# A change to a kernel

A Trainium2 kernel in raw Bass. Each change is traced through the code before it is run; then its result is given, and at the end why.

## The inputs

From the reference program:

~~~python
kernel_name = 'mk_prb_d1_jaxref_r4_ea2a1b'
~~~

The reference program's inputs, by name, type and shape:

~~~text
L0_attn_u: float32 [1, 2048, 1024]
L0_attn_Lambda_ri: float32 [64, 2]
L0_attn_p_ri: float32 [64, 2]
L0_attn_q_ri: float32 [64, 2]
L0_attn_Vc_ri: float32 [64, 64, 2]
L0_attn_Ct_ri: float32 [1, 64, 2]
L0_attn_Bp: float32 [64, 1]
L0_attn_D: float32 [1]
L0_attn_log_step: float32 [1]
L0_ffn_gate_Wq: int32 [2752, 512]
L0_ffn_up_Wq: int32 [2752, 512]
L0_ffn_down_Wq: int32 [1024, 1376]
L0_ffn_gate_scale: float32 [2752, 16]
L0_ffn_gate_zero: float32 [2752, 16]
L0_ffn_up_scale: float32 [2752, 16]
L0_ffn_up_zero: float32 [2752, 16]
L0_ffn_down_scale: float32 [1024, 43]
L0_ffn_down_zero: float32 [1024, 43]
~~~

## The kernel

This version passes the check below. Parts that the changes do not touch are left out, as marked.

~~~python
import numpy as np
import concourse.bass as bass
from concourse import mybir
from contextlib import ExitStack
S, H, I, NS = 2048, 1024, 2752, 64
P = 128
SB = 512
GROUP = 64
NG = 10
NT = 21
TAIL = 96
TB = 64
KH = 4
KC = 11
NU = 44
L = H
M8 = L // P
EPS = 1e-5
XS_LOG = 8
XS, WS, HS = 2.0 ** XS_LOG, 2.0 ** 10, 2.0 ** -2
A11, A12, S2, S1, S3, S4, A22 = range(7)
B11, B21, T2, T1, T3, B22, T4 = range(7)
BANK = (0, 1, 0, 2, 0, 2, 0)
OPENS = (True, True, False, True, False, False, False)
TURN = (0, 3, 2, 1, 4, 5, 6)
TURN_POS = {j: i for i, j in enumerate(TURN)}
W_ORDER = (B11, B21, B22, T1, T3, T2, T4)
D_ORDER = (B11, B21, B22, T1, T4, T3, T2)
W_POS = {j: i for i, j in enumerate(W_ORDER)}
D_POS = {j: i for i, j in enumerate(D_ORDER)}
T_ORDER = (T1, T3, T2, T4)
T_POS = {j: i for i, j in enumerate(T_ORDER)}
E_ORDER = (A11, S3)
L_ORDER = (A12, A22, S1, S2, S4)
E_POS = {j: i for i, j in enumerate(E_ORDER)}
L_POS = {j: i for i, j in enumerate(L_ORDER)}
H_PLACE = {A11: (0, 0), S3: (0, 0), S2: (0, 0), S1: (0, 1), A12: (1, 0), S4: (1, 0), A22: (1, 1)}
W_PLACE = {B11: (0, 0), T1: (0, 0), B21: (0, 1), T4: (0, 1), T3: (1, 0), B22: (1, 1), T2: (1, 1)}
def unit(t, p):
    if t < 2:
        return 2 * p + t
    if t == 20:
        return 43 if p else 40
    if t == 21:
        return 41 + p
    return 4 * (t // 2) + 2 * (t % 2) + p
def products_before(n):
    return 7 * n if n <= 41 else 7 * 41 + 2 * (n - 41) + (5 if n > 43 else 0)
def full(n):
    return n if n <= 40 else 41
def full_before(n):
    return n - 1 if n <= 40 else 40
PHASE_A = products_before(NU)
def split_step(n, i):
    return 2 * (n - 3) + i
def half_steps(t):
    if t % 7 == 5:
        return [(t // 7 + 1, 0)] if t // 7 + 1 <= NG else []
    if t % 7 == 0:
        return [(t // 7, 1)] if t // 7 <= NG else []
    return []
# ... lines 62 to 76 left out
SLABS = _slabs()
SLAB = {s: m for m, s in enumerate(SLABS)}
NIBBLES = [sum(s[0] != "tail" for s in SLABS[:m + 1]) for m in range(len(SLABS))]
def slab_gate(t):
    return SLAB["gate", t]
def slab_up(t):
    return SLAB["up", t]
def down_slab(g, kh, half):
    return SLAB["down", g, half] if g < NG else SLAB["tail", kh, half]
def slab_arrived(m):
    return sum(64 if s[:2] == ("tail", 0) else 32 for s in SLABS[m % 2:m + 1:2])
def split_place(g, j):
    return 7 * g + D_POS[j]
def sum_place(g, j):
    return 4 * g + T_POS[j]
SPLITS = 7 * (NG + 1)
def conv_pieces(sp_, i):
    if sp_ == 0:
        return [] if i < 3 else [10, 11] if i == 13 else [i - 3]
    return [12 * sp_ + i - 2] if i >= 2 else []
def s4_plus_int4_swiglu(nc, x_d, raw_gate, raw_up, raw_v, raw_down, raw_tail,
# ... lines 98 to 101 left out
    ALU, ACT, AX = mybir.AluOpType, mybir.ActivationFunctionType, mybir.AxisListType
    ctx = ExitStack()
    with ctx:
        def sem(name):
            return ctx.enter_context(nc.semaphore(name))
        BASE, END = 1152, 229344
        ctx.enter_context(nc.sbuf_tensor("arena", [P, (END - BASE) // 4 - 8], f32))
        size = {f32: 4, i32: 4, f16: 2}
        def at(name, shape, dt, place):
            n = size[dt]
            for d in shape[1:]:
                n *= d
            assert place % 32 == 0 and place + n <= END - BASE, (name, place, n)
            return nc.alloc_sbuf_tensor_at(name, shape, dt, offset=BASE + place)
# ... lines 116 to 149 left out
        def small(name, shape, dt=f32):
            n = size[dt]
            for d in shape[1:]:
                n *= d
            t = at(name, shape, dt, place[0])
            place[0] += (n + 31) // 32 * 32
            return t
# ... lines 157 to 183 left out
        px = [ctx.enter_context(nc.psum_tensor(f"px{i}", [P, SB], f32)) for i in range(2)]
        py = [ctx.enter_context(nc.psum_tensor(f"py{i}", [P, SB], f32)) for i in range(2)]
        pz = [ctx.enter_context(nc.psum_tensor(f"pz{i}", [P, SB], f32)) for i in range(2)]
        pv = [ctx.enter_context(nc.psum_tensor(f"pv{i}", [P, SB], f32)) for i in range(2)]
        banks = (px, py, pz)
        kpad = nc.dram_tensor("kpad", [2, P + L // 2], f32, kind="Internal").ap()
        h_d = nc.dram_tensor("h_d", [8, 7, P, KC, 2 * P], f16, kind="Internal").ap()
        w_d = nc.dram_tensor("w_d", [7, P, KC, 2 * SB], f16, kind="Internal").ap()
        xc_d = nc.dram_tensor("xc_d", [2, 2, P, 2, 2, KH, SB], f16, kind="Internal").ap()
# ... lines 193 to 198 left out
        dhi_done, dlo_done, dsum_done = (sem(n) for n in ("dhi_done", "dlo_done", "dsum_done"))
        prod_done, snap_done, u1_done, sil_done, u2_done, hf_done = \
            (sem(n) for n in ("prod_done", "snap_done", "u1_done", "sil_done", "u2_done", "hf_done"))
        ehi_done, elo_done, lhi_done, llo_done, hs3_done, hsum_done, hzero_done = \
            (sem(n) for n in ("ehi_done", "elo_done", "lhi_done", "llo_done", "hs3_done", "hsum_done", "hzero_done"))
# ... lines 204 to 219 left out
        def w_place_of(j):
            mat, kh = W_PLACE[j]
            return wf[:, 0, mat, :, kh * 256:(kh + 1) * 256]
        def w_dest(t, j, part):
            return wo[t % 2][:, j, part, :].rearrange("p (a w) -> p a w", a=2)
        def v_source(j):
            return wf[:, 0, 1, :, 0:256] if j == 2 else wf[:, 0, 0, :, j * 256:(j + 1) * 256]
        def d_place_of(g, j):
            half_, kh = W_PLACE[j]
            return wf[:, 1, half_, kh, :]
        def d_dest(q):
            return ds[q % 3][:, :, :]
        def h_place_of(p, j):
            t, b = H_PLACE[j]
            return hf[p][:, t, b, :].rearrange("p (i s) -> p i s", i=4)
        def x_dest(q, j, part):
            return xo[q // 4][:, j, part, :, (q % 4) * P:(q % 4 + 1) * P]
        def head_bank(n):
            return (pv[0], pv[1], px[1], py[1], pz[1])[n % 5] if n < 28 else pv[n % 2]
        def head_bank_free(n):
            if n < 5:
                return 0
            if n < 28:
                return n - 4
            return max(n - 1, 28 if n < 30 else 0)
        HT = {A11: (0, 0), A12: (0, 1), A22: (1, 1)}
        SUM_ORDER = (S1, S3, S2, S4)
        def x_tiles(q):
            return x_first[q] if q < 4 else x_second[q % 2]
        def x_sum(q, i):
            return sum_first[q % 3][:, i, :] if q < 4 else sum_second[i][:, :]
        def u_views(i, part):
            v = xc[i][:, :, part, :, :].rearrange("p a k s -> p a (k s)")
            return v[:, :, 0:2 * P], v[:, :, 2 * P:4 * P]
        def u_dest(i, part):
            return us[i][:, part, :, :].rearrange("p k s -> p (k s)").rearrange("p (a w) -> p a w", a=2)
        block = ctx.enter_context(nc.Block())
        @block.sync
        def _(sp):
            def load_x(q):
                b = 8 * (q // 4) + q % 4
                if q >= 6:
                    sp.wait_ge(xt_done, 7 * (q - 1))
                s = (0, 1, 2, 3, 4, 5, 4, 5)[q]
                for h in range(2):
                    sp.dma_start(x_tiles(q)[:, h, :], x_d[(b + 4 * h) * P:(b + 4 * h + 1) * P, :]).then_inc(x_in[s], 16)
            def load_slab(m, words, scales):
                slot = m % 2
                if m >= 2:
                    sp.wait_ge(deq_done, m - 1)
                sp.dma_start(raw[:, slot, :], words).then_inc(slab_in[slot], 16)
                sp.dma_start(sz[:, slot, :, :].rearrange("p z w -> p (z w)"),
                             scales[:, None, :].broadcast_to((4, 32, 1024))).then_inc(slab_in[slot], 16)
# ... lines 273 to 298 left out
            def down_step(n, i):
                t = split_step(n, i)
                for g, h in half_steps(t):
                    load(down_slab(g, 0, h) + 2)
                    if g == NG:
                        load(down_slab(g, 1, h) + 2)
                if 1 <= t <= SPLITS:
                    store_w((t - 1) // 7, D_ORDER[(t - 1) % 7])
            def store_h(g, p, j):
                if j in E_POS:
                    sp.wait_ge(elo_done, 2 * (2 * g + p) + E_POS[j] + 1)
                else:
                    sp.wait_ge(llo_done, 5 * (2 * g + p) + L_POS[j] + 1)
                sp.dma_start(h_d[4 * p:4 * p + 4, j, :, g, :].rearrange("i p w -> p i w"),
                             hs[:, j, :, :, :].rearrange("p i a s -> p i (a s)")).then_inc(hs_out[j], 16)
            def store_w(g, j):
                q = split_place(g, j)
                sp.wait_ge(dlo_done, q + 1)
                sp.dma_start(w_d[j, :, g, :], d_dest(q).rearrange("p a w -> p (a w)"))\
                    .then_inc(ds_out[q % 3], 16)
            def store_xc(p, blk, kh, j):
                sp.dma_start(xc_d[p, blk, :, kh, :, :, :].rearrange("p a k s -> p (a k s)"),
                             xo[p][:, j, :, :, :].rearrange("p a k s -> p (a k s)")).then_inc(xc_out, 16)
            def load_angle(n):
                m = n - 8
                if m > 0:
                    sp.wait_ge(resolvent_done, m)
                sp.dma_start(angle[:, :, :], angle_d[m:m + 1].broadcast_to((P, 2, P))).then_inc(angle_in, 16)
# ... lines 327 to 351 left out
            for p in range(2):
                for blk, kh, j in ((0, 0, A11), (0, 1, A12), (1, 0, S1), (1, 1, A22)):
                    store_xc(p, blk, kh, j)
            load(slab_gate(2) + 2)
            down_step(2, 0)
            store_h(0, 0, A11)
            store_h(0, 0, S3)
            down_step(2, 1)
            for j in L_ORDER:
                store_h(0, 0, j)
            load(slab_up(2) + 2)
# ... lines 363 to 366 left out
            for g in range(1, NG):
# ... lines 368 to 371 left out
                if g > 1:
                    for j in (S1, S2, S4):
                        store_h(g - 1, 0, j)
                down_step(n, 0)
                store_h(g - 1, 1, A12)
                store_h(g - 1, 1, A22)
                load(slab_up(2 * g + 1) + 2)
                down_step(n, 1)
                if 2 <= g <= 3:
                    load_angle(4 * g + 1)
                store_h(g - 1, 1, S1)
                down_step(n + 1, 0)
                store_h(g - 1, 1, S2)
                store_h(g, 0, A11)
                down_step(n + 1, 1)
                store_h(g - 1, 1, S4)
                store_h(g, 0, S3)
                if 2 <= g <= 3:
                    load_angle(4 * g + 2)
                load(slab_gate(2 * g + 2) + 2)
                down_step(n + 2, 0)
                store_h(g, 1, A11)
                load(slab_up(2 * g + 2) + 2)
                down_step(n + 2, 1)
                store_h(g, 1, S3)
                if 2 <= g <= 3:
                    load_angle(4 * g + 3)
                down_step(n + 3, 0)
                store_h(g, 0, A12)
                store_h(g, 0, A22)
                down_step(n + 3, 1)
                if g == 1:
                    load_angle(8)
                    sp.wait_ge(kzero_done, 1)
                    for h in range(2):
                        sp.dma_start(kpad[h:h + 1, 0:P], zrow[0:1, :]).then_inc(kpad_out, 16)
                if g == 6:
                    sp.wait_ge(krow_done, 1)
                    sp.dma_start(kpad[:, P:].rearrange("n (b a) -> b n a", b=M8), krow[:, :, :]).then_inc(kpad_out, 16)
            load(slab_gate(21) + 2)
            for j in (S1, S2, S4):
                store_h(NG - 1, 0, j)
            down_step(40, 0)
            store_h(NG - 1, 1, A12)
            store_h(NG - 1, 1, A22)
            down_step(40, 1)
            store_h(NG - 1, 1, S1)
            down_step(41, 0)
            store_h(NG - 1, 1, S2)
            store_h(NG, 0, A11)
            down_step(41, 1)
            store_h(NG - 1, 1, S4)
            store_h(NG, 0, S3)
            def load_wd(j):
                for g in (NG - 2, NG - 1, NG):
                    q = split_place(g, j)
                    sp.wait_ge(ds_out[q % 3], 16 * (q // 3 + 1))
                sp.dma_start(wd[j][:, :, :, :].rearrange("p k a w -> p (k a w)"),
                             w_d[j].rearrange("p k w -> p (k w)")).then_inc(wd_in[j], 16)
            def load_hr(sp_, j, s):
                n = 7 * sp_ + j
                slot = 2 * (n % 2) + s
                if n >= 2:
                    sp.wait_ge(down_done, 2 * (n - 2) + s + 1)
                if sp_ in (0, 2) and s == 0:
                    sp.wait_ge(hs_out[j], 16 * (21 + sp_ // 2))
                sp.dma_start(hr[slot][:, :, :, :].rearrange("p k a s -> p (k a s)"),
                             h_d[2 * sp_ + s, j].rearrange("p k w -> p (k w)")).then_inc(hr_in[slot], 16)
            def load_acc(sp_, s):
                if sp_ > 0:
                    sp.wait_ge(out_done[s], 32 * sp_)
                tile = 8 * (sp_ // 2) + 2 * (sp_ % 2) + s
                for h in range(2):
                    sp.dma_start(acc[s][:, h, :], x_d[(tile + 4 * h) * P:(tile + 4 * h + 1) * P, :])\
                        .then_inc(acc_in[s], 16)
            def load_xc(sp_, s, h):
                n = 4 * sp_ + 2 * s + h
                if n >= 2:
                    sp.wait_ge(conv_done, 3 * (n - 1))
                    sp.wait_ge(u_done, n - 1)
                i = 2 * (sp_ % 2) + s
                sp.dma_start(xc[h][:, :, :, :, :].rearrange("p a b k s -> p (a b k) s"),
                             xc_d[sp_ // 2, h, :, :, :, :, i * P:(i + 1) * P].rearrange("p a b k s -> p (a b k) s"))\
                    .then_inc(xc_in[h], 16)
            def store_out(sp_, s):
                tile = 8 * (sp_ // 2) + 2 * (sp_ % 2) + s
                sp.wait_ge(acc_done, 14 * sp_ + 12 + s + 1)
                sp.wait_ge(conv_added, 12 * sp_ + 6 * s + 6)
                for h in range(2):
                    sp.dma_start(out_d[(tile + 4 * h) * P:(tile + 4 * h + 1) * P, :], acc[s][:, h, :])\
                        .then_inc(out_done[s], 16)
            sp.wait_ge(wlo_done, 7 * 21 + 3)
            load_wd(0)
            store_h(NG, 0, A12)
            store_h(NG, 0, A22)
            sp.wait_ge(prod_done, products_before(42))
            load_hr(0, 0, 0)
            load_hr(0, 0, 1)
            for j in (S1, S2, S4):
                store_h(NG, 0, j)
            sp.dma_start(flip[:, :], flip_d).then_inc(flip_in, 16)
            sp.wait_ge(kpad_out, 48)
            for n in range(2):
                sp.dma_start(kshift[:, n, :], bass.AP(kpad.tensor, n * (P + L // 2) + 1, [[1, P], [1, SB]]))\
                    .then_inc(kshift_in, 16)
            store_h(NG, 1, A12)
            store_h(NG, 1, A22)
            sp.wait_ge(prod_done, PHASE_A)
            load_hr(0, 1, 0)
            load_hr(0, 1, 1)
            sp.wait_ge(hf_done, 88)
            for i in range(3):
                sp.wait_ge(ds_out[i], 16 * ((SPLITS - 1 - i) // 3 + 1))
            load_acc(0, 0)
            load_acc(0, 1)
            sp.wait_ge(xc_out, 16 * 8)
            load_xc(0, 0, 0)
            load_hr(0, 2, 0)
            load_hr(0, 2, 1)
            load_xc(0, 0, 1)
            load_hr(0, 3, 0)
            load_hr(0, 3, 1)
            load_wd(5)
            load_hr(0, 4, 0)
            load_xc(0, 1, 0)
            load_hr(0, 4, 1)
            for j in (A11, S3, S1, S2, S4):
                store_h(NG, 1, j)
            load_hr(0, 5, 0)
            load_hr(0, 5, 1)
            load_xc(0, 1, 1)
            for j in range(7):
                sp.wait_ge(hs_out[j], 16 * 22)
            load_wd(6)
            load_hr(0, 6, 0)
            load_hr(0, 6, 1)
            for sp_ in range(1, 4):
                for j in range(7):
                    if j == 1:
                        store_out(sp_ - 1, 0)
                        load_acc(sp_, 0)
                    load_hr(sp_, j, 0)
                    if j == 0:
                        load_xc(sp_, 0, 0)
                    if j == 4:
                        load_xc(sp_, 1, 0)
                    if j == 1:
                        store_out(sp_ - 1, 1)
                        load_acc(sp_, 1)
                    load_hr(sp_, j, 1)
                    if j == 1:
                        load_xc(sp_, 0, 1)
                    if j == 5:
                        load_xc(sp_, 1, 1)
            store_out(3, 0)
            store_out(3, 1)
            for s in range(2):
                sp.wait_ge(out_done[s], 128)
        @block.gpsimd
        def _(pool):
            pool.memset(below[:, :], -15.0 / 32).then_inc(below_done, 1)
            pool.memset(half[:, :], -0.5).then_inc(pool_order, 1)
            pool.memset(zrow[:, :], 0.0).then_inc(kzero_done, 1)
            pool.memset(sc[:, 7:8], float(np.e)).then_inc(pool_order, 1)
            def x_rstd(q):
                c = slice(2 * q, 2 * q + 2)
                if q == 0:
                    pool.wait_ge(pool_order, 2)
                pool.wait_ge(stat_done, q + 1)
                pool.tensor_tensor(rstd[:, c], vs[:, c], half[:, :], ALU.pow).then_inc(pool_order, 1)
                pool.wait_ge(pool_order, q + 3)
                pool.tensor_tensor(nmr[:, c], negm[:, c], rstd[:, c], ALU.mult).then_inc(rstd_done, 1)
            def x_sums(q):
                pool.wait_ge(xn_done, 2 * q + 2)
                if q == 3:
                    pool.wait_ge(xt_done, 7)
                if q >= 5:
                    pool.wait_ge(xt_done, 7 * q)
                x = x_tiles(q)
                a11, a12, a21, a22 = (x[:, h, c * SB:(c + 1) * SB] for h in range(2) for c in range(2))
                o1, o3, o2, o4 = (x_sum(q, i) for i in range(4))
                pool.tensor_tensor(o1, a21, a22, ALU.add).then_inc(xsum_done, 1)
                pool.tensor_tensor(o3, a11, a21, ALU.subtract).then_inc(xsum_done, 1)
                pool.wait_ge(xsum_done, 4 * q + 2)
                pool.tensor_tensor(o2, a22, o3, ALU.subtract).then_inc(xsum_done, 1)
                pool.wait_ge(xsum_done, 4 * q + 3)
                pool.tensor_tensor(o4, a12, o2, ALU.subtract).then_inc(xsum_done, 1)
            def w_low(t, j):
                pool.wait_ge(whi_done, 7 * t + W_POS[j] + 1)
                pool.tensor_tensor(w_dest(t, j, 1), w_place_of(j), w_dest(t, j, 0), ALU.subtract).then_inc(wlo_done, 1)
            def v_low(j):
                pool.wait_ge(whi_done, 7 * 21 + j + 1)
                pool.tensor_tensor(w_dest(21, j, 1), v_source(j), w_dest(21, j, 0), ALU.subtract).then_inc(wlo_done, 1)
            def d_low(g, j):
                q = split_place(g, j)
                pool.wait_ge(dhi_done, q + 1)
                pool.tensor_tensor(d_dest(q)[:, 1, :], d_place_of(g, j), d_dest(q)[:, 0, :], ALU.subtract)\
                    .then_inc(dlo_done, 1)
            def down_step(n, i):
                t = split_step(n, i)
                for g, h in half_steps(t):
                    if g == NG:
                        pool.wait_ge(dlo_done, split_place(NG - 1, T2 if h else T4) + 1)
                        pool.memset(wf[0:P - TB, 1, h, 1, :], 0.0).then_inc(wzero_done, 1)
                if 0 <= t < SPLITS:
                    d_low(t // 7, D_ORDER[t % 7])
            def h_low(g, p, j):
                if j in E_POS:
                    pool.wait_ge(ehi_done, 2 * (2 * g + p) + E_POS[j] + 1)
                    said = elo_done
                else:
                    pool.wait_ge(lhi_done, 5 * (2 * g + p) + L_POS[j] + 1)
                    said = llo_done
                pool.tensor_tensor(hs[:, j, :, 1, :], h_place_of(p, j), hs[:, j, :, 0, :], ALU.subtract)\
                    .then_inc(said, 1)
            def c22(n):
                pool.wait_ge(snap_done, 4 * full(n) + 4)
                pool.tensor_tensor(u3[:, :], u3[:, :], s5[:, :], ALU.add).then_inc(u2_done, 1)
            def h_zero(p):
                pool.wait_ge(llo_done, 5 * (2 * (NG - 1) + p) + 5)
                pool.wait_ge(hsum_done, 3 * (2 * (NG - 1) + p) + 3)
                pool.memset(hf[p][0:P - TB, 1, :, :], 0.0).then_inc(hzero_done, 1)
# ... lines 594 to 625 left out
            down_step(2, 0)
            h_low(0, 0, A11)
            h_low(0, 0, S3)
            down_step(2, 1)
            for j in L_ORDER:
                h_low(0, 0, j)
            c22(2)
            for j in (B11, B21):
                w_low(2, j)
            h_low(0, 1, A11)
            for j in (B22, T1, T3):
                w_low(2, j)
            down_step(3, 0)
            h_low(0, 1, S3)
            for j in (T2, T4):
                w_low(2, j)
# ... lines 642 to 645 left out
            for g in range(1, NG):
                n = 4 * g
                if g > 1:
                    for j in (S1, S2, S4):
                        h_low(g - 1, 0, j)
                h_low(g - 1, 1, A12)
                down_step(n, 0)
                w_low(2 * g + 1, B11)
                h_low(g - 1, 1, A22)
                w_low(2 * g + 1, B21)
                down_step(n, 1)
                c22(n)
                w_low(2 * g + 1, B22)
                h_low(g - 1, 1, S1)
                w_low(2 * g + 1, T1)
                w_low(2 * g + 1, T3)
                down_step(n + 1, 0)
                h_low(g - 1, 1, S2)
                h_low(g, 0, A11)
                w_low(2 * g + 1, T2)
                w_low(2 * g + 1, T4)
                down_step(n + 1, 1)
                c22(n + 1)
                h_low(g - 1, 1, S4)
                h_low(g, 0, S3)
                h_low(g, 1, A11)
                down_step(n + 2, 0)
                w_low(2 * g + 2, B11)
# ... lines 674 to 676 left out
                w_low(2 * g + 2, B22)
                h_low(g, 1, S3)
                w_low(2 * g + 2, T1)
                h_low(g, 0, A12)
                down_step(n + 3, 0)
                w_low(2 * g + 2, T3)
                h_low(g, 0, A22)
                w_low(2 * g + 2, T2)
                w_low(2 * g + 2, T4)
                down_step(n + 3, 1)
                c22(n + 3)
                if g == 5:
                    pool.wait_ge(kcol_done, 1)
                    pool.partition_all_reduce(kabs[:, :], kcol[:, :], P, bass.bass_isa.ReduceOp.absmax)\
                        .then_inc(kabs_done, 1)
            for j in (S1, S2, S4):
                h_low(NG - 1, 0, j)
            h_zero(0)
# ... lines 695 to 697 left out
            down_step(40, 0)
            h_low(NG - 1, 1, A12)
            h_low(NG - 1, 1, A22)
            down_step(40, 1)
            c22(40)
            h_low(NG - 1, 1, S1)
            down_step(41, 0)
            down_step(41, 1)
            h_low(NG - 1, 1, S2)
            h_low(NG, 0, A11)
            h_low(NG - 1, 1, S4)
            h_zero(1)
            h_low(NG, 0, S3)
            h_low(NG, 0, A12)
            h_low(NG, 0, A22)
            h_low(NG, 0, S1)
            h_low(NG, 0, S2)
            h_low(NG, 0, S4)
            h_low(NG, 1, A12)
            h_low(NG, 1, A22)
            c22(43)
            for j in (A11, S3, S1, S2, S4):
                h_low(NG, 1, j)
        @block.scalar
        def _(act):
            act.dma_start(ident[:, :], ident_d).then_inc(ident_in, 16)
            def normalize(q):
                act.wait_ge(rstd_done, q + 1)
                x = x_tiles(q)
                for h in range(2):
                    c = 2 * q + h
                    act.activation(x[:, h, :], x[:, h, :], ACT.Identity, scale=rstd[:, c:c + 1],
                                   bias=nmr[:, c:c + 1]).then_inc(xn_done, 1)
            def x_high(q, j):
                n = 7 * q + j
                act.wait_ge(xt_done, n + 1)
                act.activation(x_dest(q, j, 0), head_bank(n)[:, :].rearrange("p (k s) -> p k s", k=KH),
                               ACT.Copy).then_inc(xhi_done, 1)
            def nibble(m, w):
                slot = m % 2
                act.wait_ge(slab_in[slot], slab_arrived(m))
                byte = raw[:, slot, :].bitcast(u8).rearrange("p (w b) -> p w b", b=4)[:, :, 0]
                act.activation(w.bitcast(i32)[:, 0, :], byte, ACT.Identity, scale=1.0 / 16, bias=below[:, 0:1])\
                    .then_inc(nibble_done, 1)
            def gate_nibble(t):
                if t >= 1:
                    act.wait_ge(wlo_done, 7 * t)
                nibble(slab_gate(t), wf[:, 0, 0, :, :])
            def up_nibble(t):
                if t >= 1:
                    act.wait_ge(wlo_done, 7 * t)
                nibble(slab_up(t), wf[:, 0, 1, :, :])
            def down_nibble(g, h):
                if g >= 1:
                    act.wait_ge(dlo_done, split_place(g - 1, T2 if h else T4) + 1)
                nibble(SLAB["down", g, h], wf[:, 1, h, :, :])
            def w_high(t, j):
                if j in T_POS:
                    act.wait_ge(wsum_done, 4 * t + T_POS[j] + 1)
                else:
                    act.wait_ge(deq_done, (slab_up(t) if j == B22 else slab_gate(t)) + 1)
                if t >= 2:
                    act.wait_ge(prod_done, products_before(unit(t - 2, 1)) + TURN_POS[j] + 1)
                act.activation(w_dest(t, j, 0), w_place_of(j), ACT.Copy).then_inc(whi_done, 1)
            def v_high(j):
                if j == 2:
                    act.wait_ge(wsum_done, 4 * 21 + 1)
                else:
                    act.wait_ge(deq_done, slab_gate(21) + 1)
                act.wait_ge(prod_done, products_before(unit(19, 1)) + TURN_POS[j] + 1)
                act.activation(w_dest(21, j, 0), v_source(j), ACT.Copy).then_inc(whi_done, 1)
            def d_high(g, j):
                q = split_place(g, j)
                if j in T_POS:
                    act.wait_ge(dsum_done, sum_place(g, j) + 1)
                else:
                    half_, kh = W_PLACE[j]
                    act.wait_ge(deq_done, down_slab(g, kh, half_) + 1)
                    if g == NG and kh == 1:
                        act.wait_ge(wzero_done, half_ + 1)
                if q >= 3:
                    act.wait_ge(ds_out[q % 3], 16 * (q // 3))
                act.activation(d_dest(q)[:, 0, :], d_place_of(g, j), ACT.Copy).then_inc(dhi_done, 1)
            def down_step(n, i):
                t = split_step(n, i)
                for g, h in half_steps(t):
                    if g < NG:
                        down_nibble(g, h)
                if 0 <= t < SPLITS:
                    d_high(t // 7, D_ORDER[t % 7])
            def h_high(g, p, j):
                n = unit(2 * g + H_PLACE[j][0], p)
                if j == S3:
                    act.wait_ge(hs3_done, 2 * g + p + 1)
                elif j in (S1, S2, S4):
                    act.wait_ge(hsum_done, 3 * (2 * g + p) + (S1, S2, S4).index(j) + 1)
                else:
                    act.wait_ge(hf_done, 2 * n + H_PLACE[j][1] + 1)
                    if g == NG and j in (A12, A22):
                        act.wait_ge(hzero_done, p + 1)
                if g + p > 0:
                    act.wait_ge(hs_out[j], 16 * (2 * g + p))
                act.activation(hs[:, j, :, 0, :], h_place_of(p, j), ACT.Copy)\
                    .then_inc(ehi_done if j in E_POS else lhi_done, 1)
            def snap_s1(n):
                act.wait_ge(prod_done, products_before(n) + TURN_POS[0] + 1)
                if n == 43:
                    act.wait_ge(hf_done, 2 * (n - 2) + 2)
                act.activation(py[n % 2][:, :], px[n % 2][:, :], ACT.Copy).then_inc(snap_done, 1)
            def snap_s5(n):
                act.wait_ge(prod_done, products_before(n) + TURN_POS[3] + 1)
                if n >= 1:
                    act.wait_ge(u2_done, full(n))
                act.activation(s5[:, :], pz[n % 2][:, :], ACT.Copy).then_inc(snap_done, 1)
            def snap_u2(n):
                act.wait_ge(prod_done, products_before(n) + TURN_POS[2] + 1)
                if n >= 1:
                    act.wait_ge(hf_done, 2 * full_before(n) + 1)
                act.activation(u2[:, :], px[n % 2][:, :], ACT.Copy).then_inc(snap_done, 1)
            def snap_u3(n):
                act.wait_ge(prod_done, products_before(n) + TURN_POS[4] + 1)
                if n >= 1:
                    act.wait_ge(hf_done, 2 * full_before(n) + 2)
                act.activation(u3[:, :], px[n % 2][:, :], ACT.Copy).then_inc(snap_done, 1)
            def silu_first(n):
                act.wait_ge(prod_done, products_before(n) + TURN_POS[1] + 1)
                if n >= 1:
                    act.wait_ge(hf_done, 2 * full_before(n) + 1)
                act.activation(g1[:, :], py[n % 2][:, :], ACT.Silu, scale=1.0 / (XS * WS)).then_inc(sil_done, 1)
            def silu_second(n):
                act.wait_ge(prod_done, products_before(n) + 7)
                if n >= 1:
                    act.wait_ge(hf_done, 2 * n)
                act.activation(sil[:, :], px[n % 2][:, :], ACT.Silu, scale=1.0 / (XS * WS)).then_inc(sil_done, 1)
            def load_wd(j):
                for g in (NG - 2, NG - 1, NG):
                    q = split_place(g, j)
                    act.wait_ge(ds_out[q % 3], 16 * (q // 3 + 1))
                act.dma_start(wd[j][:, :, :, :].rearrange("p k a w -> p (k a w)"),
                              w_d[j].rearrange("p k w -> p (k w)")).then_inc(wd_in[j], 16)
            def silu_tail(n):
                act.wait_ge(prod_done, products_before(n) + 1)
                act.wait_ge(hf_done, 2 * n)
                act.activation(g1[P - TB:P, :], px[n % 2][0:TB, :], ACT.Silu, scale=1.0 / (XS * WS)).then_inc(sil_done, 1)
                act.wait_ge(prod_done, products_before(n) + 2)
                act.activation(sil[P - TB:P, :], py[n % 2][0:TB, :], ACT.Silu, scale=1.0 / (XS * WS)).then_inc(sil_done, 1)
            act.wait_ge(below_done, 1)
            gate_nibble(0)
            normalize(0)
            normalize(1)
            up_nibble(0)
            w_high(0, B11)
            w_high(0, B21)
            for j in range(7):
                x_high(0, j)
            normalize(2)
            w_high(0, B22)
            w_high(0, T1)
            w_high(0, T3)
            for j in range(7):
                x_high(1, j)
            normalize(3)
            w_high(0, T2)
            w_high(0, T4)
            for j in range(7):
                x_high(2, j)
            for j in range(7):
                x_high(3, j)
            normalize(4)
            gate_nibble(1)
            snap_s1(0)
            w_high(1, B11)
            w_high(1, B21)
            for j in range(2):
                x_high(4, j)
            normalize(5)
            up_nibble(1)
            snap_s5(0)
            for j in range(2, 4):
                x_high(4, j)
            snap_u2(0)
            for j in range(4, 6):
                x_high(4, j)
            snap_u3(0)
            x_high(4, 6)
            silu_first(0)
            w_high(1, B22)
            w_high(1, T1)
            w_high(1, T3)
            for j in range(0, 2):
                x_high(5, j)
            w_high(1, T2)
            w_high(1, T4)
            for j in range(2, 4):
                x_high(5, j)
            silu_second(0)
            normalize(6)
            for j in range(4, 7):
                x_high(5, j)
            snap_s1(1)
            for j in range(0, 2):
                x_high(6, j)
            normalize(7)
            snap_s5(1)
            for j in range(2, 4):
                x_high(6, j)
            snap_u2(1)
            for j in range(4, 7):
                x_high(6, j)
            snap_u3(1)
            silu_first(1)
            for j in range(7):
                x_high(7, j)
            silu_second(1)
            gate_nibble(2)
            h_high(0, 0, A11)
            snap_s1(2)
            down_step(2, 0)
            h_high(0, 0, A12)
            h_high(0, 0, S3)
            snap_s5(2)
            h_high(0, 0, A22)
            h_high(0, 0, S1)
            snap_u2(2)
            h_high(0, 0, S2)
            down_step(2, 1)
            snap_u3(2)
            silu_first(2)
            h_high(0, 0, S4)
            silu_second(2)
            up_nibble(2)
# ... lines 929 to 931 left out
            w_high(2, B21)
            h_high(0, 1, A11)
            snap_s5(3)
            w_high(2, B22)
            w_high(2, T1)
            snap_u2(3)
            w_high(2, T3)
            h_high(0, 1, S3)
            down_step(3, 1)
            snap_u3(3)
# ... lines 942 to 944 left out
            for g in range(1, NG):
# ... lines 946 to 948 left out
                if g > 1:
                    h_high(g - 1, 0, S2)
                    h_high(g - 1, 0, S4)
                snap_s1(n)
                h_high(g - 1, 1, A12)
                down_step(n, 0)
                w_high(2 * g + 1, B11)
                snap_s5(n)
                h_high(g - 1, 1, A22)
                w_high(2 * g + 1, B21)
                snap_u2(n)
                up_nibble(2 * g + 1)
                silu_first(n)
                down_step(n, 1)
                snap_u3(n)
                w_high(2 * g + 1, B22)
                h_high(g - 1, 1, S1)
                w_high(2 * g + 1, T1)
                silu_second(n)
                w_high(2 * g + 1, T3)
                snap_s1(n + 1)
                down_step(n + 1, 0)
                h_high(g - 1, 1, S2)
                h_high(g, 0, A11)
                snap_s5(n + 1)
                w_high(2 * g + 1, T2)
                snap_u2(n + 1)
                silu_first(n + 1)
                down_step(n + 1, 1)
                w_high(2 * g + 1, T4)
                snap_u3(n + 1)
                h_high(g - 1, 1, S4)
                h_high(g, 0, S3)
                gate_nibble(2 * g + 2)
                silu_second(n + 1)
                h_high(g, 1, A11)
                snap_s1(n + 2)
                down_step(n + 2, 0)
                w_high(2 * g + 2, B11)
                snap_s5(n + 2)
                w_high(2 * g + 2, B21)
                snap_u2(n + 2)
                up_nibble(2 * g + 2)
                silu_first(n + 2)
                down_step(n + 2, 1)
                snap_u3(n + 2)
                w_high(2 * g + 2, B22)
                h_high(g, 1, S3)
                w_high(2 * g + 2, T1)
                silu_second(n + 2)
                h_high(g, 0, A12)
                w_high(2 * g + 2, T3)
                snap_s1(n + 3)
                down_step(n + 3, 0)
                h_high(g, 0, A22)
                w_high(2 * g + 2, T2)
                snap_s5(n + 3)
                w_high(2 * g + 2, T4)
                snap_u2(n + 3)
                silu_first(n + 3)
                down_step(n + 3, 1)
                snap_u3(n + 3)
                h_high(g, 0, S1)
            gate_nibble(21)
            silu_second(39)
            h_high(NG - 1, 0, S2)
            h_high(NG - 1, 0, S4)
            snap_s1(40)
            down_step(40, 0)
            v_high(0)
            v_high(1)
            snap_s5(40)
            v_high(2)
            h_high(NG - 1, 1, A12)
            snap_u2(40)
            h_high(NG - 1, 1, A22)
            silu_first(40)
            down_step(40, 1)
            snap_u3(40)
            h_high(NG - 1, 1, S1)
            silu_second(40)
            h_high(NG - 1, 1, S2)
            down_step(41, 0)
            h_high(NG, 0, A11)
            h_high(NG - 1, 1, S4)
            h_high(NG, 0, S3)
            silu_tail(41)
            load_wd(1)
            load_wd(2)
            h_high(NG, 0, A12)
            h_high(NG, 0, A22)
            h_high(NG, 0, S1)
            h_high(NG, 0, S2)
            silu_tail(42)
            h_high(NG, 0, S4)
            snap_s1(43)
            h_high(NG, 1, A12)
            h_high(NG, 1, A22)
            snap_s5(43)
            snap_u2(43)
            silu_first(43)
            load_wd(3)
            snap_u3(43)
            silu_second(43)
            load_wd(4)
            for j in (A11, S3, S1, S2, S4):
                h_high(NG, 1, j)
            act.wait_ge(kscale_done, 1)
            scale = ksc[:, 0:1].bitcast(f32)
            act.wait_ge(flip_done, 1)
            act.activation(strip[0][:, 0, :], pv[0][:, :], ACT.Copy, scale=scale).then_inc(strip_hi, 1)
            act.wait_ge(flip_done, 2)
            act.activation(strip[1][:, 0, :], pv[1][:, :], ACT.Copy, scale=scale).then_inc(strip_hi, 1)
            act.wait_ge(csum_done, 1)
            act.activation(strip[2][:, 0, :], ctmp[:, :], ACT.Copy, scale=scale).then_inc(strip_hi, 1)
            for n in range(16):
                if n % 2 == 1:
                    act.wait_ge(csum_done, 1 + n + n // 2 + 1)
                    act.activation(xc[1][:, 0, 0, :, :].rearrange("p k s -> p (k s)"), ctmp[:, :], ACT.Copy)\
                        .then_inc(a_hi, 1)
                act.wait_ge(csum_done, 1 + (n + 1) + (n + 1) // 2)
                if n >= 2:
                    act.wait_ge(conv_done, 3 * (n - 1))
                act.activation(us[n % 2][:, 0, :, :].rearrange("p k s -> p (k s)"), ctmp[:, :], ACT.Copy)\
                    .then_inc(u_hi, 1)
        @block.tensor
        def _(pe):
            pe.wait_ge(ident_in, 16)
            def x_transposes(q, j):
                n = 7 * q + j
                if j in HT:
                    h, c = HT[j]
                    pe.wait_ge(xn_done, 2 * q + h + 1)
                    src = x_tiles(q)[:, h, c * SB:(c + 1) * SB]
                else:
                    i = SUM_ORDER.index(j)
                    pe.wait_ge(xsum_done, 4 * q + i + 1)
                    src = x_sum(q, i)
                if head_bank_free(n):
                    pe.wait_ge(xlo_done, head_bank_free(n))
                for kk in range(KH):
                    first = 2 * P * (kk % 2) + kk // 2
                    done = pe.transpose(head_bank(n)[:, kk * P:(kk + 1) * P], src[:, first:first + 2 * P - 1:2], ident[:, :])
                done.then_inc(xt_done, 1)
            def products(n, t, p, j):
                if n == 0:
                    pe.wait_ge(xlo_done, 22 + j)
                if n == 2:
                    pe.wait_ge(xlo_done, 50 + j)
                if p == 0:
                    pe.wait_ge(wlo_done, 7 * t + W_POS[j] + 1)
                if j == 0 and n == 43:
                    pe.wait_ge(hf_done, 2 * (n - 2) + 2)
                elif j == 0 and n >= 2:
                    pe.wait_ge(sil_done, 2 * (n - 2) + 2)
                if j == 3 and n >= 2:
                    pe.wait_ge(u1_done, min(n, 41) - 1)
                if j in (1, 2, 4, 5, 6):
                    pe.wait_ge(snap_done, 4 * full(n) + {1: 1, 2: 1, 4: 3, 5: 2, 6: 4}[j])
                bank = banks[BANK[j]][n % 2]
                if j == 0 and n < 2:
                    pe.matmul(py[n][:, :], wo[t % 2][:, 0, 0, 0:P], xo[p][:, 0, 0, 0, :], start=True, stop=True)
                for k in range(KH):
                    for wp, xp in ((0, 0), (0, 1), (1, 0)):
                        done = pe.matmul(bank[:, :], wo[t % 2][:, j, wp, k * P:(k + 1) * P], xo[p][:, j, xp, k, :],
                                         start=(j in (0, 3) and k == 0 and wp == 0 and xp == 0),
                                         stop=(k == KH - 1 and wp == 1), skip_group_check=j not in (0, 3))
                done.then_inc(prod_done, 1)
            def tail_products(n, p):
                for b in range(2):
                    bank = banks[b][n % 2]
                    if p == 0:
                        pe.wait_ge(wlo_done, 7 * 21 + 2 + b)
                    pe.wait_ge(sil_done, 2 * (n - 2) + 2)
                    parts = ((A11, 0), (A12, 1)) if b == 0 else ((S1, 0), (A22, 2))
                    for i, (xj, vj) in enumerate(parts):
                        for k in range(KH):
                            for wp, xp in ((0, 0), (0, 1), (1, 0)):
                                done = pe.matmul(bank[:, :], wo[1][:, vj, wp, k * P:(k + 1) * P], xo[p][:, xj, xp, k, :],
                                                 start=(i == 0 and k == 0 and wp == 0 and xp == 0),
                                                 stop=(i == 1 and k == KH - 1 and wp == 1))
                    done.then_inc(prod_done, 1)
            def s4_steps(n):
                if 9 <= n < 9 + M8:
                    m = n - 9
                    pe.wait_ge(resolvent_done, m + 1)
                    pe.matmul(pv[0][:, 8 * m:8 * m + 8], s4w[:, 2 + m % 2, :], vw[:, :], start=True, stop=True)\
                        .then_inc(cauchy_done, 1)
                if n == 18:
                    pe.wait_ge(roots_done, 1)
                    pe.wait_ge(tab_in, 48)
# ... lines 1140 to 1167 left out
            def down(sp_, j, s):
# ... lines 1169 to 1175 left out
                if j == 0:
                    if sp_ == 0:
                        pe.wait_ge(hf_done, 2 * (42 + s) + (2 if s else 1))
                    else:
                        pe.wait_ge(acc_done, base - 14 + 12)
                if j == 1:
                    if sp_ == 0:
                        pe.wait_ge(hf_done, 2 * (42 + s) + 2)
                    else:
                        pe.wait_ge(acc_done, base - 14 + 2)
# ... lines 1186 to 1234 left out
        def _(dve):
            chain = [0]
            def link(ins):
                chain[0] += 1
                ins.then_inc(dve_order, 1)
                dve.wait_ge(dve_order, chain[0])
# ... lines 1241 to 1255 left out
            def x_low(q, j):
                n = 7 * q + j
                dve.wait_ge(xhi_done, n + 1)
                dve.tensor_tensor(x_dest(q, j, 1), head_bank(n)[:, :].rearrange("p (k s) -> p k s", k=KH),
                                  x_dest(q, j, 0), ALU.subtract).then_inc(xlo_done, 1)
            def dequantize(m, w):
                slot = m % 2
                dve.wait_ge(slab_in[slot], slab_arrived(m))
                q, r = w.bitcast(i32), raw[:, slot, :]
                link(dve.tensor_scalar(q[:, 1, :], r, 15, None, ALU.bitwise_and))
                dve.wait_ge(nibble_done, NIBBLES[m])
                link(dve.tensor_tensor(w, q, sz[:, slot, 1:2, :].broadcast_to((P, 2, 512)), ALU.subtract))
                dve.scalar_tensor_tensor(out=w, in0=w, scalar=WS, in1=sz[:, slot, 0:1, :].broadcast_to((P, 2, 512)),
                                         op0=ALU.mult, op1=ALU.mult).then_inc(deq_done, 1)
            def gate(t):
                if t >= 1:
                    dve.wait_ge(wlo_done, 7 * t)
                dequantize(slab_gate(t), wf[:, 0, 0, :, :])
            def up(t):
                if t >= 1:
                    dve.wait_ge(wlo_done, 7 * t)
                dequantize(slab_up(t), wf[:, 0, 1, :, :])
            def down_words(g, h):
                if g >= 1:
                    dve.wait_ge(dlo_done, split_place(g - 1, T2 if h else T4) + 1)
                if g < NG:
                    dequantize(SLAB["down", g, h], wf[:, 1, h, :, :])
                else:
                    tail_words(0, h)
                    tail_words(1, h)
# ... lines 1286 to 1316 left out
            def v_sum():
                dve.wait_ge(deq_done, slab_gate(21) + 1)
                dve.tensor_tensor(v_source(2), v_source(1), v_source(0), ALU.subtract).then_inc(wsum_done, 1)
# ... lines 1320 to 1336 left out
            def c12(n):
                dve.wait_ge(prod_done, products_before(n) + TURN_POS[5] + 1)
                dve.wait_ge(snap_done, 4 * full(n) + 3)
                dve.tensor_tensor(u2[:, :], pz[n % 2][:, :], u2[:, :], ALU.add).then_inc(u1_done, 1)
            def down_step(n, i):
                t = split_step(n, i)
                for g, h in half_steps(t):
                    down_words(g, h)
                if t % 7 == 1 and 0 <= t // 7 <= NG:
                    d_sum(t // 7, T1)
                    d_sum(t // 7, T3)
                if t % 7 == 3 and 0 <= t // 7 <= NG:
                    d_sum(t // 7, T2)
                    d_sum(t // 7, T4)
            def h_free(n, t, p, b):
                g = t // 2
                if g >= 1:
                    dve.wait_ge(llo_done, 5 * (2 * (g - 1) + p) + ((4, 3), (5, 2))[t % 2][b])
            def h_first(n, t, p):
                dve.wait_ge(sil_done, 2 * n + 1)
                dve.wait_ge(u1_done, full(n) + 1)
                h_free(n, t, p, 0)
                dve.scalar_tensor_tensor(out=hf[p][:, t % 2, 0, :], in0=u2[:, :], scalar=HS / (XS * WS), in1=g1[:, :],
                                         op0=ALU.mult, op1=ALU.mult).then_inc(hf_done, 1)
            def h_second(n, t, p):
                dve.wait_ge(sil_done, 2 * n + 2)
                dve.wait_ge(u2_done, full(n) + 1)
                h_free(n, t, p, 1)
                dve.scalar_tensor_tensor(out=hf[p][:, t % 2, 1, :], in0=u3[:, :], scalar=HS / (XS * WS), in1=sil[:, :],
                                         op0=ALU.mult, op1=ALU.mult).then_inc(hf_done, 1)
            def h_tail(n, p):
                r = slice(P - TB, P)
                dve.wait_ge(sil_done, 2 * n + 1)
                dve.wait_ge(hzero_done, p + 1)
                dve.scalar_tensor_tensor(out=hf[p][r, 1, 0, :], in0=px[n % 2][r, :], scalar=HS / (XS * WS), in1=g1[r, :],
                                         op0=ALU.mult, op1=ALU.mult).then_inc(hf_done, 1)
                dve.wait_ge(sil_done, 2 * n + 2)
                dve.scalar_tensor_tensor(out=hf[p][r, 1, 1, :], in0=py[n % 2][r, :], scalar=HS / (XS * WS), in1=sil[r, :],
                                         op0=ALU.mult, op1=ALU.mult).then_inc(hf_done, 1)
            def h_s3(g, p):
                n = unit(2 * g, p)
                dve.wait_ge(hf_done, 2 * n + 2)
                dve.wait_ge(elo_done, 2 * (2 * g + p) + 1)
                a = hf[p][:, 0, 0, :]
                dve.tensor_tensor(a, a, hf[p][:, 0, 1, :], ALU.subtract).then_inc(hs3_done, 1)
            def h_s12(g, p):
                q = 2 * g + p
                n = max(unit(2 * g, p), unit(2 * g + 1, p))
                a, a21, a22 = hf[p][:, 0, 0, :], hf[p][:, 0, 1, :], hf[p][:, 1, 1, :]
                dve.wait_ge(hf_done, 2 * n + 2)
                if g == NG:
                    dve.wait_ge(hzero_done, p + 1)
                dve.tensor_tensor(a21, a21, a22, ALU.add).then_inc(hsum_done, 1)
                dve.wait_ge(hs3_done, q + 1)
                dve.wait_ge(elo_done, 2 * q + 2)
                dve.tensor_tensor(a, a22, a, ALU.subtract).then_inc(hsum_done, 1)
            def h_s4(g, p):
                q = 2 * g + p
                dve.wait_ge(llo_done, 5 * q + L_POS[A12] + 1)
                dve.wait_ge(hsum_done, 3 * q + 2)
                a12 = hf[p][:, 1, 0, :]
                dve.tensor_tensor(a12, a12, hf[p][:, 0, 0, :], ALU.subtract).then_inc(hsum_done, 1)
# ... lines 1399 to 1413 left out
                def outer(a, b_):
                    return a[:, :, None].broadcast_to((P, 2, 2)), b_[:, None, :].broadcast_to((P, 2, 2))
# ... lines 1416 to 1450 left out
            def cauchy_sums():
                dve.wait_ge(cauchy_done, M8)
                sums = pv[0][:, 0:8 * M8].rearrange("p (m j) -> p j m", j=8)
                dve.tensor_copy(e[:, 3:11, :], sums).then_inc(s4_read, 1)
# ... lines 1455 to 1502 left out
            def kernel_rows():
                dve.wait_ge(kt_done, 1)
                dve.tensor_copy(krow[:, :, :], pv[0][0:M8, 0:P].rearrange("b (a n) -> b n a", n=2)).then_inc(krow_done, 1)
# ... lines 1506 to 1784 left out
def _columns():
    r = np.arange(P)
    tiles = [256 * g + 2 * r + nib for g in range(NG) for nib in range(2)]
    even, odd = 2560 + 2 * np.arange(TAIL), 2561 + 2 * np.arange(TAIL)
    return np.concatenate(tiles + [even, odd])
def _proj_words(wq):
    t = wq[_columns()].T.reshape(4, P, I)
    main = t[:, :, :NT * P].reshape(4, P, NT, P).transpose(2, 1, 0, 3).reshape(NT, P, 512)
    return main, t[:, :, NT * P:]
def _proj_sz(scale, zero):
    order = _columns()
    t = np.stack([scale[order].T, zero[order].T]).reshape(2, 4, 4, I)
    main = t[..., :NT * P].reshape(2, 4, 4, NT, P).transpose(3, 2, 0, 1, 4).reshape(NT, 4, 1024)
    return main, t[..., NT * P:]
def _down_sz(scale, zero):
    t = np.stack([scale.T, zero.T]).reshape(2, I // GROUP, 2, 512)
    main = t[:, :4 * NG].reshape(2, NG, 4, 2, 512).transpose(1, 3, 2, 0, 4).reshape(NG, 2, 4, 1024)
    return main, t[:, 4 * NG:].transpose(2, 1, 0, 3).reshape(2, 3, 1024)
def kernel(**inputs):
# ... lines 1804 to 1822 left out
    for name, arr in arrays.items():
        arr = np.ascontiguousarray(arr)
        feeds[f"in_{name}"] = arr
        args.append(nc.dram_tensor(f"in_{name}", arr.shape, mybir.dt.from_np(arr.dtype), kind="ExternalInput").ap())
    out = nc.dram_tensor("out", (S, H), mybir.dt.float32, kind="ExternalOutput").ap()
# ... lines 1828 to 1831 left out
~~~

## The check

Each version is built for the chip and then run in the instruction-level simulator with its race detector on. The run must end, and the outputs must be finite and agree with the reference within bounds. A version can fail by a data race, a semaphore race, a deadlock, NaN or inf, wrong values, a read of memory that it has not written, or a refusal by the build. The simulator fills memory that was never written with NaN and refuses most reads of bytes that still belong to an earlier tile.

## Change 1, to the kernel above

~~~diff
--- before.py
+++ after.py
@@ -462,20 +462,16 @@
                         .then_inc(out_done[s], 16)
             sp.wait_ge(wlo_done, 7 * 21 + 3)
             load_wd(0)
-            store_h(NG, 0, A12)
-            store_h(NG, 0, A22)
+            for j in (A12, A22, S1, S2, S4):
+                store_h(NG, 0, j)
             sp.wait_ge(prod_done, products_before(42))
             load_hr(0, 0, 0)
             load_hr(0, 0, 1)
-            for j in (S1, S2, S4):
-                store_h(NG, 0, j)
             sp.dma_start(flip[:, :], flip_d).then_inc(flip_in, 16)
             sp.wait_ge(kpad_out, 48)
             for n in range(2):
                 sp.dma_start(kshift[:, n, :], bass.AP(kpad.tensor, n * (P + L // 2) + 1, [[1, P], [1, SB]]))\
                     .then_inc(kshift_in, 16)
-            store_h(NG, 1, A12)
-            store_h(NG, 1, A22)
             sp.wait_ge(prod_done, PHASE_A)
             load_hr(0, 1, 0)
             load_hr(0, 1, 1)
@@ -484,25 +480,27 @@
                 sp.wait_ge(ds_out[i], 16 * ((SPLITS - 1 - i) // 3 + 1))
             load_acc(0, 0)
             load_acc(0, 1)
+            for j in L_ORDER[:2]:
+                store_h(NG, 1, j)
+            load_hr(0, 2, 0)
+            load_hr(0, 2, 1)
             sp.wait_ge(xc_out, 16 * 8)
             load_xc(0, 0, 0)
-            load_hr(0, 2, 0)
-            load_hr(0, 2, 1)
             load_xc(0, 0, 1)
+            for j in (A11, S3, S1, S2, S4):
+                store_h(NG, 1, j)
+            load_wd(5)
             load_hr(0, 3, 0)
             load_hr(0, 3, 1)
-            load_wd(5)
+            load_xc(0, 1, 0)
             load_hr(0, 4, 0)
-            load_xc(0, 1, 0)
             load_hr(0, 4, 1)
-            for j in (A11, S3, S1, S2, S4):
-                store_h(NG, 1, j)
-            load_hr(0, 5, 0)
-            load_hr(0, 5, 1)
-            load_xc(0, 1, 1)
             for j in range(7):
                 sp.wait_ge(hs_out[j], 16 * 22)
             load_wd(6)
+            load_hr(0, 5, 0)
+            load_xc(0, 1, 1)
+            load_hr(0, 5, 1)
             load_hr(0, 6, 0)
             load_hr(0, 6, 1)
             for sp_ in range(1, 4):
@@ -822,7 +820,7 @@
             def silu_first(n):
                 act.wait_ge(prod_done, products_before(n) + TURN_POS[1] + 1)
                 if n >= 1:
-                    act.wait_ge(hf_done, 2 * full_before(n) + 1)
+                    act.wait_ge(hf_done, 2 * (n - 1) + 1)
                 act.activation(g1[:, :], py[n % 2][:, :], ACT.Silu, scale=1.0 / (XS * WS)).then_inc(sil_done, 1)
             def silu_second(n):
                 act.wait_ge(prod_done, products_before(n) + 7)
@@ -1042,8 +1040,6 @@
             silu_tail(42)
             h_high(NG, 0, S4)
             snap_s1(43)
-            h_high(NG, 1, A12)
-            h_high(NG, 1, A22)
             snap_s5(43)
             snap_u2(43)
             silu_first(43)
@@ -1051,6 +1047,8 @@
             snap_u3(43)
             silu_second(43)
             load_wd(4)
+            h_high(NG, 1, A12)
+            h_high(NG, 1, A22)
             for j in (A11, S3, S1, S2, S4):
                 h_high(NG, 1, j)
             act.wait_ge(kscale_done, 1)
~~~

### Trace

1. Hunks, in order.
 - Sync: `store_h(NG, 0, S1/S2/S4)` move ahead of the `products_before(42)` wait (`hs`, `h_d`, `hs_out`).
 - Sync: `store_h(NG, 1, A12/A22)` move from before the `PHASE_A` wait to after `load_acc`.
 - Sync: `load_hr(0, 2, *)` go before the `xc_out` wait; the other (NG,1) stores, `load_wd(5)`, `load_xc(0,1,*)`, `load_wd(6)` and `load_hr(0,5,*)` are reordered.
 - Scalar: `silu_first` waits `hf_done` for 2*(n-1)+1.
 - Scalar: `h_high(NG, 1, A12/A22)` move behind `silu_second(43)` and `load_wd(4)`.

2. Is `g1` still protected at unit 43? `silu_tail(42)` writes `g1[P - TB:P]` and `h_tail(42, 1)` reads it, giving `hf_done` 85. Before, `silu_first(43)` asked only for 2*40+1 = 81; the real protection was `h_high(NG, 1, A12)` ahead of it, which waits 2*42+0+1 = 85. That line moved away, but the new formula gives 2*42+1 = 85. For n = 1, 20, 40 the value is 1, 39, 79, as before. Closed by the new wait.

3. Did the snaps also lean on the moved waits (85 and 86)? `snap_s1(43)` already preceded them and waits 84. `snap_s5(43)` writes `s5`, last read by `c22(40)`; it waits `u2_done` 41. `snap_u2(43)` waits 81 and `snap_u3(43)` waits 82, the last readers being `h_first(40)` and `h_second(40)`; tail units use neither buffer. `silu_second(43)` waits 86 for `sil`. In PSUM, unit 43 uses `px[1]`, `py[1]`, `pz[1]`, while `h_tail(42)` reads `px[0]`, `py[0]`; the Trainium skill's PSUM page makes collisions a matter of bank and quadrant, and these banks differ.

4. PE loses the indirect 86 it got through `snap_s5(43)`. Does `down` need it? At `sp_ == 0`, j = 0, s = 0 it waits 85; j = 0, s = 1 waits 88; j = 1, s = 0 waits 86. These explicit waits agree with `px[0]` read first and `py[0]` second by `h_tail(42)`. The bank choice itself is left out.

5. Is there a cycle through `c22(43)`? Pool runs `h_low(NG,1,A12)`, `h_low(NG,1,A22)`, then `c22(43)`. The first two now need scalar past `silu_second(43)`: `prod_done` `products_before(43)+7` and `hf_done` 86. Products of 43 need `wlo_done`, `u1_done` 40 and snaps up to 168; the last is `snap_u3(43)`, ahead of `silu_second`. None needs `u2_done` 42. `load_wd(4)` needs `ds_out` for g up to 10; the last `store_w` is at t = 77, in `down_step(41, 1)`, and Pool's last `d_low` is earlier too. Then `h_high(NG,1,A12)` needs `hs_out` 16*21, met by `store_h(NG, 0, A12)`. `c22(43)` follows and `h_second(43)` brings 88. No cycle in the printed lines.

6. First sync hunk: S4 of (NG,0) needs `llo_done` 105, behind scalar's `silu_tail(42)`. That needs `tail_products(42)`, which waits `sil_done` 82, not any `hr` load. The `flip` DMA already came after these stores. Closed.

7. Removed waits before `load_hr(0, 1, *)`: `llo_done` 106 and 107. `PHASE_A` remains, and scalar reaches `snap_u3(43)` only after 85. `hf`, `hs` and `sil` stayed in use after that load in the passing code, so those were not what the lost wait guarded.

8. Does `load_hr(0, 2, *)` block the first `load_xc`? It needs `down_done` 1 and 2, steps i = 0, 1; `conv_pieces(0, i)` is empty for i < 3. It needs `hs_out[2]` at 336, stored earlier. Closed.

9. The (NG,1) stores now precede `load_hr(0,3,*)`. Scalar finishes those `h_high` before its strips, which conv piece 0 at i = 3 presumably needs; hr for j = 1 and 2 and both first xc halves are already issued. `load_xc(0,1,0)` waits `conv_done` 3, piece 2 at i = 5, whose hr is `load_hr(0,2,1)`. `load_hr(0,4,0)` then waits 5. `load_xc(0,1,1)` waits `conv_done` 6, piece 5 at i = 8, needing `load_hr(0,4,0)`, already issued; `load_hr(0,5,1)` is first needed at i = 11. Increments per slot keep their order.

10. `load_wd(5)` used to follow `down_done` 4; now it follows 2, plus `llo_done` 110. `load_wd(6)` drops from `down_done` 8 to 6 but keeps all `hs_out` at 352. The placement of `wd[5]` and `wd[6]` is left out, as are `conv`, `strips`, `u_sum` and the DVE order. `wd[5]` over strip scratch is the remaining doubt; no printed line shows such an overlap.

11. Forecast: a pass. The riskiest change is `silu_first(43)` overwriting `g1`, closed by `act.wait_ge(hf_done, 2 * (n - 1) + 1)`. Behind it comes a possible race on the hidden place of `wd[5]`.

Verdict before the run: it passes the check (chance of passing: 80 in 100).

### Result

The version passed the check.

## Why change 1 passed

A near version failed with a data race:

~~~text
RaceCondition: Single-core race (core 0)
WRITE(g1_62) without proper synchronization with prior op READ(g1_62) which is DVE instruction #812, but this WRITE is only synchronized with DVE instructions through #811.
Prior Instruction I-13344 : DVE TensorScalarPtr wait:S[hzero_done]>=2 out=[dt.float32@hf1_65_set+132096:[[2048, 64], [1, 512]]] in=[dt.float32@px0_set+32768:[[512, 64], [1, 512]], 0.00000095367431640625, dt.float32@g1_62_set+32768:[[512, 64], [1, 512]]] op0=AluOpType.mult reverse0=False op1=AluOpType.mult reverse1=False apply_transpose=False is_tensor_scalar_addr=False is_scalar_tensor_tensor=True is_tensor_tensor_scan=False negate_second_output=False  update:S[hf_done]++1
[cut]
~~~

From that version to this one:

~~~diff
--- before.py
+++ after.py
@@ -821,5 +821,5 @@
                 act.wait_ge(prod_done, products_before(n) + TURN_POS[1] + 1)
                 if n >= 1:
-                    act.wait_ge(hf_done, 2 * full_before(n) + 1)
+                    act.wait_ge(hf_done, 2 * (n - 1) + 1)
                 act.activation(g1[:, :], py[n % 2][:, :], ACT.Silu, scale=1.0 / (XS * WS)).then_inc(sil_done, 1)
             def silu_second(n):
~~~

The likeliest break was `g1`. `silu_tail(42)` fills `g1[P - TB:P]`, and `h_tail(42, 1)` reads it and raises `hf_done` to 85. `silu_first(43)` then overwrites all of `g1`.

In the earlier passing kernel `silu_first` asked only for 2*40+1 = 81. Scalar's own queue supplied the rest: `h_high(NG, 1, A12)` and `h_high(NG, 1, A22)` stood ahead of it, waiting for 85 and 86. The change moves both behind `silu_second(43)`, so the write needs a wait of its own. `act.wait_ge(hf_done, 2 * (n - 1) + 1)` gives 85 at n = 43 and the same values as before for n = 1 to 40.

The near version differs only in that line. Its message names the read: DVE, `hzero_done>=2`, 64 partitions, `px0` and `g1_62`, which is `h_tail(42, 1)`. The writer is not printed; it is likely `silu_first(43)`, the one `g1` write whose wait the differing line changes. There the highest `hf_done` wait ahead of it is 84, in `silu_tail(42)` and `snap_s1(43)`, one short of the read's 85. DVE #811 is not itself the increment to 84: `h_s12(NG, 0)`, which `h_high(NG, 0, S2)` awaits ahead of `silu_tail(42)`, runs between the two.

The deciding rule, from code and message: where one engine overwrites what another engine reads, a wait, on the write or ahead of it on its queue, must cover that engine's last read.

On a chip. No chip run of this version is shown, and a pass in the simulator leaves that open.

The trace in hindsight. The forecast was right. Step 2 decided it: 81 from the old formula, 85 from the moved `h_high`, 85 from the new one. No step's conclusion proved false here. Step 5 names `wlo_done` among the needs of the products of 43, but unit 43 has p = 1 and that wait stands under `if p == 0:`; the slip does not touch its conclusion. Steps 4, 9 and 10 lean on left-out lines: the bank used by `down`, what conv piece 0 "presumably" needs, and the place of `wd[5]` and `wd[6]`. The pass settles step 10's doubt for the checker only: no race was reported on `wd[5]` after its load moved from `down_done` 4 to 2, nor on `wd[6]` from 8 to 6. Step 5's order without a cycle is also borne out.

To carry over. When an instruction with a semaphore wait is moved later on its engine's queue, check each write it used to precede for a reader that only that wait covered, above all where an index formula skips special units such as the tail.
